# A change to a kernel

A Trainium2 kernel in raw Bass. Each change is traced through the code before it is run; then its result is given, and at the end why.

## The inputs

The reference program's inputs, by name, type and shape:

~~~text
x: float32 [6250, 64]
src: int32 [200000]
dst: int32 [200000]
edge_attr_64: float32 [200000, 64]
L0_gnn_Wl1: float32 [64, 64]
L0_gnn_bl1: float32 [64]
L0_gnn_Wr1: float32 [64, 64]
L0_gnn_br1: float32 [64]
L0_gnn_We1: float32 [64, 64]
L0_gnn_att1: float32 [64]
L0_gnn_bo1: float32 [64]
L0_gnn_Wl2: float32 [64, 64]
L0_gnn_bl2: float32 [64]
L0_gnn_Wr2: float32 [64, 64]
L0_gnn_br2: float32 [64]
L0_gnn_We2: float32 [64, 64]
L0_gnn_att2: float32 [64]
L0_gnn_bo2: float32 [64]
L0_gnn_Wskip: float32 [64, 64]
L0_gnn_bskip: float32 [64]
L1_gnn_eps: float32 []
L1_gnn_W1: float32 [64, 64]
L1_gnn_b1: float32 [64]
L1_gnn_W2: float32 [64, 64]
L1_gnn_b2: float32 [64]
L1_gnn_gamma: float32 [64]
L1_gnn_beta: float32 [64]
L2_gnn_qk_w: float32 [64, 64]
L2_gnn_qk_b: float32 [64]
L2_gnn_v_w: float32 [64, 64]
L2_gnn_v_b: float32 [64]
L2_gnn_o_w: float32 [64, 64]
L2_gnn_o_b: float32 [64]
L2_gnn_ln_g: float32 [64]
L2_gnn_ln_b: float32 [64]
L3_gnn_W1: float32 [64, 128]
L3_gnn_b1: float32 [128]
L3_gnn_W2: float32 [128, 64]
L3_gnn_b2: float32 [64]
~~~

## The kernel

This version passes the check below. Parts that the changes do not touch are left out, as marked.

~~~python
import concourse.bass as bass
from concourse import mybir
from contextlib import ExitStack
import numpy as np
F32 = mybir.dt.float32
BF16 = mybir.dt.bfloat16
I32 = mybir.dt.int32
I16 = mybir.dt.int16
ALU = mybir.AluOpType
ACT = mybir.ActivationFunctionType
AX = mybir.AxisListType
P = 128
# ... lines 13 to 23 left out
TG = 4
# ... lines 25 to 27 left out
HB = 2 * NT
HALF = P // 2
# ... lines 30 to 43 left out
NWC = -(-NW // P)
# ... lines 45 to 58 left out
    def sb(self, name, shape, dt=F32, ctx=None):
        return (ctx or self.ctx).enter_context(self.nc.sbuf_tensor(name, shape, dt))
    def ps(self, name, shape, dt=F32, ctx=None):
        return (ctx or self.ctx).enter_context(self.nc.psum_tensor(name, shape, dt))
    def sem(self, name):
        self.sems.append(self.held.enter_context(self.nc.semaphore(name)))
        return self.sems[-1]
def clear_gone(pool, k):
    for sem in k.gone_sems:
# ... lines 68 to 84 left out
def fill(pe, k, bank, products):
    for _ in range(products):
        pe.matmul(bank[:, 0:P], k.ones[:], k.ident[:], start=True, stop=True)
# ... lines 88 to 91 left out
def layer_norm(nc, k, tag, src, dst, tmp, st, relu_in=False, relu_out=False, add_to=None, filled=0):
# ... lines 93 to 96 left out
    with ExitStack() as own:
# ... lines 98 to 103 left out
        def _(dve):
            for j, (a, z) in enumerate(PARTS):
# ... lines 106 to 113 left out
            for j, (a, z) in enumerate(PARTS):
# ... lines 115 to 130 left out
        def _(act):
# ... lines 132 to 134 left out
            for j, (a, z) in enumerate(PARTS):
# ... lines 136 to 147 left out
def linear(nc, k, tag, h, w_d, width, out, ident, ring=None, rows_d=None, src_d=None, code_d=None):
# ... lines 149 to 151 left out
    last = len(groups) - 1
    with ExitStack() as own:
# ... lines 154 to 198 left out
        def _(act):
            for g, (a, z) in enumerate(groups):
# ... lines 201 to 206 left out
        def _(dve):
# ... lines 208 to 210 left out
            for g, (a, z) in enumerate(groups):
                dve.wait_ge(s_made, g + 1)
                dve.tensor_copy(out[:, a:z, 0:width], made[g % 2][:, 0:z - a, 0:width]).then_inc(s_out, 1)
class Counting:
    def __init__(self, k, ctx):
        sb = lambda n, s, d=F32: k.sb("adj_" + n, s, d, ctx)
        self.low = sb("low", [P, NCH + SPARE])
# ... lines 218 to 224 left out
        self.tiles = sb("tiles", [P, 2, NT, WT, WD], BF16)
class Ring:
    def __init__(self, k, tag, ctx):
        self.rows = k.sb(tag + "_rows", [P, RING, GC, D + 1], F32, ctx)
        self.idx = k.sb(tag + "_idx", [P, RING, GC], I32, ctx)
        sem = lambda n: k.ctx.enter_context(k.nc.semaphore(f"{tag}_{n}"))
# ... lines 231 to 235 left out
def store_rows(sp, ring, rows_d, xlr, s_evacuated):
    for a, z in PIECES:
        sp.wait_ge(s_evacuated, z)
        at = slice(a * TG, min(z * TG, NT))
        sp.dma_start(rows_d.rearrange("(t p) f -> p t f", p=P)[:, at, :], xlr[:, at, 0:D]).then_inc(ring.s_stored, 16)
# ... lines 241 to 255 left out
def store_right(eng, xr_d, xr3, empty_row, s_xr_out, parts, s_part=None):
    for n, (a, z) in enumerate(parts):
# ... lines 258 to 266 left out
def prologue(nc, k, ins, x, h, square, stats, vec, eps_sb, identb, iota_node, turns_sb, dst16_d, code_d, scr_d, mm_d, plan, xlr,
             ring, rows_d, xr_d):
    ident, ones = k.ident, k.ones
# ... lines 270 to 288 left out
    low, key, winbase, iota_lo, iota_key, wtab = (plan.low, plan.key, plan.winbase, plan.iota_lo, plan.iota_key,
# ... lines 290 to 293 left out
    with ExitStack() as own:
        sb = lambda n, sh, d=F32: k.sb("pro_" + n, sh, d, own)
# ... lines 296 to 329 left out
        first = sb("first", [P, NWC])
        last = sb("last", [P, NWC])
# ... lines 332 to 377 left out
        def _(act):
# ... lines 379 to 384 left out
            for j, (a, z) in enumerate(PARTS):
# ... lines 386 to 406 left out
            for level in range(3):
                for j, (a, z) in enumerate(PARTS):
# ... lines 409 to 418 left out
        def _(pe):
# ... lines 420 to 450 left out
            for j, what in enumerate((first, last)):
# ... lines 452 to 456 left out
        def _(pool):
# ... lines 458 to 480 left out
            def left_over(level):
                for j, (a, z) in enumerate(PARTS):
# ... lines 483 to 523 left out
        def edge_keys(dve):
# ... lines 525 to 529 left out
            dve.tensor_copy(low[:, 0:NCH], cond[:].bitcast(I32))
# ... lines 531 to 535 left out
        def normalize(dve):
# ... lines 537 to 543 left out
            for j, (a, z) in enumerate(PARTS):
# ... lines 545 to 599 left out
        def window_search(dve, a):
# ... lines 601 to 604 left out
            dve.tensor_tensor_reduce(junk[:], cond[:], down[:], 1.0, 0.0, ALU.mult, ALU.max, accum_out=first[:, a:a + 1])
# ... lines 606 to 608 left out
        def window_table(dve):
            dve.tensor_scalar(first[:], first[:], -1.0, BIG, ALU.mult, ALU.add)
# ... lines 611 to 614 left out
            dve.tensor_tensor(first[:], first[:], junk[:, 0:NWC], ALU.min)
            dve.drain()
            dve.tensor_tensor(last[:], last[:], first[:], ALU.subtract)
# ... lines 618 to 634 left out
        def _(dve):
# ... lines 636 to 639 left out
            dve.memset(ones[:], 1.0)
# ... lines 641 to 646 left out
            dve.memset(low[:, NCH:], 0.0)
# ... lines 648 to 659 left out
def gat_edges(nc, k, tag, ea_d, src_d, dst16_d, code_d, rows_d, xr_d, we_d, att_d, acc, top, ident,
              iota_node, turns_sb, plan, adj_d, second, xlr, rest, ring):
    names = ("masked", "message", "fifth", "relu", "score", "top", "weight", "turned", "evac", "sum", "acc",
             "topped", "olded")
    s = {n: k.sem(f"{tag}_{n}") for n in names}
    delay = {"masked": 0, "message": 0, "fifth": 0, "relu": 1, "score": 1, "top": 2, "weight": 2, "turned": 2, "evac": 2,
             "sum": 3, "acc": 4, "topped": 3, "olded": 2}
# ... lines 667 to 669 left out
    s_hot = [k.sem(f"{tag}_hot_{x}") for x in ("first", "even", "odd")]
    s_used = [k.sem(f"{tag}_used_{x}") for x in ("first", "even", "odd")]
# ... lines 672 to 684 left out
    with ExitStack() as own:
        sb = lambda n, sh, d=F32: k.sb(f"{tag}_{n}", sh, d, own)
# ... lines 687 to 712 left out
        def _(sp):
# ... lines 714 to 726 left out
            def group_parts(u, first=False):
                g = group_of(sp, pair, group, u)
                if not first:
# ... lines 730 to 732 left out
            def range_parts(u):
# ... lines 734 to 739 left out
                blocks = [sp.snap(half[0], min_val=0, max_val=HB), sp.snap(half[1], min_val=1, max_val=HB - 1)]
                for j in range(2):
                    sp.dma_start(xr[HALF * j:HALF * (j + 1), u, :],
                                 xr_d[bass.ds(blocks[j], 1), :, :]).then_inc(s_ld[u], 16)
# ... lines 744 to 776 left out
        def _(pool):
# ... lines 778 to 780 left out
            def gather(summed, u, filled):
                pool.wait_ge(s_id[u], filled * 32 + 16)
                pool.sem_inc(s_loaded, 1)
                pool.wait_ge(s["sum"], summed)
# ... lines 785 to 792 left out
            with pool.Fori(1, WOVEN) as i:
                for u in range(RING):
                    gather(count("sum", i * RING + u, RING), u, i)
            for u in range(ODD):
                gather(count("sum", WOVEN * RING + u, RING), u, WOVEN)
            freed, gone = pool.alloc_register(tag + "_pool_freed"), pool.alloc_register(tag + "_pool_gone")
            pool.reg_mov(freed, count("sum", TAIL, RING))
# ... lines 800 to 806 left out
        def _(dve):
            dve.sem_inc(s["sum"], FREE + 3)
# ... lines 809 to 850 left out
            def hot(slot, w):
                c = dve.snap(here, min_val=0, max_val=NCH + SPARE - 1)
                dve.tensor_scalar(plan.hot_lo[:, slot, :], plan.iota_lo[:], plan.low[:, bass.ds(c, 1)], None, ALU.is_equal)
# ... lines 854 to 866 left out
            def turn(i, woven):
                tiles = [dve.snap(r, min_val=0, max_val=IDLE) for r in carry]
                for u in range(TURN):
# ... lines 870 to 886 left out
                    dve.wait_ge(s["sum"], count("sum", step, 4))
# ... lines 888 to 909 left out
            def drained(u):
# ... lines 911 to 924 left out
                dve.wait_ge(s["sum"], count("sum", step, 4))
# ... lines 926 to 943 left out
        def _(act):
            for n in ("fifth", "weight", "evac"):
                act.sem_inc(s[n], FREE)
            if second:
                for level in range(3):
                    for j, (a, z) in enumerate(PARTS):
# ... lines 950 to 965 left out
            def visit(step, u, drained=False):
# ... lines 967 to 981 left out
                act.wait_ge(s["sum"], count("sum", step, 4))
# ... lines 983 to 1034 left out
        def _(pe):
# ... lines 1036 to 1061 left out
            def turn(i, woven, first=False):
                visits(i * RING, RING, i, woven, first)
            def visits(first_step, many, filled, woven, first=False, back=None, slot=0):
                for u in range(many):
# ... lines 1066 to 1090 left out
                    if not (first and u < 3):
# ... lines 1092 to 1097 left out
                        last.then_inc(s["sum"], 1)
# ... lines 1099 to 1117 left out
            for u in range(DRAIN):
# ... lines 1119 to 1134 left out
                if u < 3:
# ... lines 1136 to 1141 left out
                    last.then_inc(s["sum"], 1)
                count_edges(TAIL + u, counts[u % 2])
@phase
def gat_merge(nc, k, tag, acc, top, filled=0):
    s_diff, s_exp = k.sem(tag + "_merge_diff"), k.sem(tag + "_merge_exp")
    k.sems.append(k.adjacency_stored[0])
    with ExitStack() as own:
# ... lines 1149 to 1154 left out
        low, high, every = slice(0, HALF), slice(HALF, P), slice(0, P)
# ... lines 1156 to 1164 left out
        def _(dve):
            dve.memset(odd[:], CEIL)
            dve.drain()
            dve.tensor_copy(odd[low, 1:NT], tops[low, 0:NT - 1, 1])
# ... lines 1169 to 1175 left out
            dve.wait_ge(s_exp, 1)
            dve.tensor_tensor(wide[:, :, 0, :], wide[:, :, 0, :], scale(every, 0, 0), ALU.mult)
            dve.tensor_tensor(wide[low, 0:NT - 1, 1, :], wide[low, 0:NT - 1, 1, :], scale(low, 1, 1), ALU.mult)
            dve.tensor_tensor(wide[high, :, 1, :], wide[high, :, 1, :], scale(high, 1, 0), ALU.mult)
            dve.drain()
            dve.tensor_tensor(wide[low, 1:NT, 0, :], wide[low, 1:NT, 0, :], wide[low, 0:NT - 1, 1, :], ALU.add)
            dve.tensor_tensor(wide[high, :, 0, :], wide[high, :, 0, :], wide[high, :, 1, :], ALU.add)
        @block.scalar
        def _(act):
            act.wait_ge(s_diff, 1)
            act.activation(fall[:], fall[:], ACT.Exp).then_inc(s_exp, 1)
        if filled:
            @block.tensor
            def _(pe):
                pe.wait_ge(s_exp, 1)
                fill(pe, k, bank, filled)
def gat_mean(nc, k, acc, out, bias_sb, st, add=None):
# ... lines 1193 to 1207 left out
def propagate(nc, k, tag, adj_d, src, parts, out, deg, scale=None, eps_sb=None, bias=None, out_d=None):
# ... lines 1209 to 1213 left out
    W = 3 * D + 1
# ... lines 1215 to 1217 left out
    with ExitStack() as own:
# ... lines 1219 to 1264 left out
        def _(act):
            act.sem_inc(s_st, 2)
            for level in range(3):
                for j, (a, z) in enumerate(PARTS):
# ... lines 1269 to 1284 left out
        def _(dve):
# ... lines 1286 to 1290 left out
            for level in range(2):
                for j, (a, z) in enumerate(PARTS):
# ... lines 1293 to 1329 left out
def mlp(nc, k, tag, h, wa_d, hid, wb_d, bias_row, out, ident):
# ... lines 1331 to 1334 left out
    last = len(groups) - 1
    with ExitStack() as own:
# ... lines 1337 to 1352 left out
        def _(pe):
# ... lines 1354 to 1360 left out
            def first(g):
# ... lines 1362 to 1380 left out
            for g in range(1, last + 3):
                if g <= last:
                    turn(g)
                if 1 <= g <= last + 1:
                    first(g - 1)
# ... lines 1386 to 1388 left out
        def _(act):
            for g, (a, z) in enumerate(groups):
# ... lines 1391 to 1396 left out
        def _(dve):
# ... lines 1398 to 1406 left out
            for g, (a, z) in enumerate(groups):
# ... lines 1408 to 1417 left out
def batch_norm(nc, k, z, h, x, ones, gb_d):
# ... lines 1419 to 1422 left out
    with ExitStack() as own:
        sb = lambda n, s: k.sb("bn_" + n, s, F32, own)
# ... lines 1425 to 1476 left out
        def _(pe):
            for j in range(2):
                pe.wait_ge(s_sq, j + 1)
                pe.matmul(tot[:, 64 * j:64 * j + D], ones[:], sums[:, j, :], start=True, stop=True).then_inc(s_mm, 1)
            pe.wait_ge(s_row, 1)
            pe.matmul(bp[:, 0:2 * D], ones[0:1, :], row[:].rearrange("o a f -> o (a f)"), start=True, stop=True).then_inc(s_bp, 1)
# ... lines 1483 to 1487 left out
        def _(act):
            for j, (a, b) in enumerate(PARTS):
# ... lines 1490 to 1493 left out
@phase
def keys_and_values(nc, k, h, w_d, keys, values, ident):
    s_w, s_one, s_turned, s_ht, s_keys, s_vals, s_kout, s_vout = (
        k.sem("kv_" + x) for x in ("w", "one", "turned", "ht", "keys", "values", "keys_out", "values_out"))
    groups = tile_groups()
    last = len(groups) - 1
    with ExitStack() as own:
        wk = k.sb("kv_wk", [D + 1, 2, D], F32, own)
        wv = k.sb("kv_wv", [D + 1, D], F32, own)
        ht = k.sb("kv_ht", [D + 1, 2, TG * P], F32, own)
        turned = [k.ps(f"kv_tp{j}", [P, TG * P], F32, own) for j in range(2)]
        kp = [k.ps(f"kv_kp{j}", [P, TG * P], F32, own) for j in range(2)]
        vp = [k.ps(f"kv_vp{j}", [P, 512], F32, own) for j in range(2)]
        block = own.enter_context(nc.Block())
        @block.gpsimd
        def _(pool):
            clear_gone(pool, k)
        @block.sync
        def _(sp):
            for j in range(2):
                sp.dma_start(wk[:, j, :], w_d[:, 0:D]).then_inc(s_w, 16)
            sp.dma_start(wv[:], w_d[:, D:2 * D]).then_inc(s_w, 16)
        @block.tensor
        def _(pe):
            def turn(g):
                a, z = groups[g]
                if g >= 2:
                    pe.wait_ge(s_ht, g - 1)
                for t in range(a, z):
                    op = pe.transpose(turned[g % 2][0:D, (t - a) * P:(t - a + 1) * P], h[:, t, :], ident[:])
                op.then_inc(s_turned, 1)
            def apply(g):
                a, z = groups[g]
                n = (z - a) * P
                pe.wait_ge(s_ht, g + 1)
                if g >= 2:
                    pe.wait_ge(s_kout, g - 1)
                    pe.wait_ge(s_vout, g - 1)
                    pe.nop(nofuse=True)
                pe.matmul(kp[g % 2][:, 0:n], wk[:].rearrange("p a f -> p (a f)"), ht[:, g % 2, 0:n],
                          start=True, stop=True).then_inc(s_keys, 1)
                for t in range(a, z):
                    op = pe.matmul(vp[g % 2][:, (t - a) * D:(t - a + 1) * D], ht[:, g % 2, (t - a) * P:(t - a + 1) * P],
                                   wv[:], start=True, stop=True)
                op.then_inc(s_vals, 1)
            turn(0)
            fill(pe, k, kp[1], 10)
            pe.wait_ge(s_w, 48)
            pe.wait_ge(s_one, 1)
            for g in range(1, last + 1):
                turn(g)
                apply(g - 1)
            apply(last)
        @block.scalar
        def _(act):
            for g, (a, z) in enumerate(groups):
                act.wait_ge(s_turned, g + 1)
                if g >= 2:
                    act.wait_ge(s_vals, g - 1)
                n = (z - a) * P
                act.activation(ht[0:D, g % 2, 0:n], turned[g % 2][0:D, 0:n], ACT.Copy).then_inc(s_ht, 1)
        @block.vector
        def _(dve):
            dve.memset(ht[D:D + 1, :, :], 1.0).then_inc(s_one, 1)
            for g, (a, z) in enumerate(groups):
                n = (z - a) * P
                dve.wait_ge(s_keys, g + 1)
                dve.tensor_copy(keys[:, a:z, :].rearrange("p t n -> p (t n)"), kp[g % 2][:, 0:n]).then_inc(s_kout, 1)
                dve.wait_ge(s_vals, g + 1)
                dve.tensor_copy(values[:, a:z, :].rearrange("p t f -> p (t f)"), vp[g % 2][:, 0:(z - a) * D]
                                ).then_inc(s_vout, 1)
@phase
def attention(nc, k, adj_d, keys, values, out, ident, ones):
    GT = 4
    GROUPS = NT // GT
    LAST = NT - GROUPS * GT
    W = GT * P
    U = 2 * W
    END = NT - 1
    UNITS = END // 2
# ... lines 1574 to 1586 stand in the diff
        fold = k.sb("at_fold", [P, D], F32, own)
        pick = k.sb("at_pick", [P, 1], F32, own)
        five = k.sb("at_five", [P, 1], F32, own)
        minus = k.sb("at_minus", [P, 1], F32, own)
        ask = k.sb("at_ask", [P, 2, GT, P], F32, own)
        adj = k.sb("at_adj", [P, GT, NT * P], BF16, own)
        ex = k.sb("at_ex", [P, ES, GT, 2, P], F32, own)
# ... lines 1594 to 1600 stand in the diff
        sps = [k.ps(f"at_s{j}", [P, U], F32, own) for j in range(2)]
        vps = [k.ps(f"at_v{j}", [P, W], F32, own) for j in range(2)]
        dps = k.ps("at_d", [P, W], F32, own)
        fps = k.ps("at_f", [P, W], F32, own)
        block = own.enter_context(nc.Block())
        @block.gpsimd
        def _(pool):
            clear_gone(pool, k)
        folded = fps[:, 0:GT * (D + 1)].rearrange("p (a f) -> p a f", f=D + 1)
        def units_in(tiles):
            return UNITS if tiles == GT else FEW
        def end_score(tiles):
            return fps[:, W - tiles * P:W]
        def blocks(u, tiles):
            if tiles == GT:
                return [(2 * u + h, h, slice(0, GT)) for h in range(2)]
            return [(2 * GT * u + 2 * q + h, h, slice(q, q + 1)) for q in range(GT) for h in range(2)]
        def turned_unit(bank):
            return bank[:].rearrange("p (h a d) -> p a h d", h=2, d=P)
# ... lines 1620 to 1636 stand in the diff
        def _(sp):
            def group(g, tiles):
                for p in range(NPC):
                    sp.wait_ge(s_weight, units_of(g, (4 * p + 3 if p < NPC - 1 else UNITS) - (UNITS + 1)))
                    at = slice(p * PIECE * P, ((p + 1) * PIECE if p < NPC - 1 else NT) * P)
                    sp.dma_start(adj[:, 0:tiles, at], adj_d[bass.ds(g * GT, tiles), :, at].rearrange("a p f -> p a f")
                                 ).then_inc(s_in[p], 16)
            def ask_next(g, slot, tiles=GT):
                sp.wait_ge(s_score, units_of(g - 2, UNITS))
                sp.nop(nofuse=True)
                sp.dma_start(ask[:, slot, 0:tiles, :], keys[:, bass.ds(g * GT, tiles), :]).then_inc(s_ask[slot], 16)
            for slot in range(2):
                sp.dma_start(ask[:, slot, :, :], keys[:, slot * GT:slot * GT + GT, :]).then_inc(s_ask[slot], 16)
            group(0, GT)
            with sp.Fori(0, GROUPS // 2 - 1) as i:
                ask_next(i * 2 + 2, 0)
                group(i * 2 + 1, GT)
                ask_next(i * 2 + 3, 1)
                group(i * 2 + 2, GT)
            ask_next(GROUPS, 0, LAST)
            group(GROUPS - 1, GT)
            group(GROUPS, LAST)
        @block.tensor
        def _(pe):
            pe.sem_inc(s_score, AHEAD)
            pe.sem_inc(s_value, AHEAD)
            pe.sem_inc(s_ones, AHEAD)
            pe.wait_ge(s_set, 1)
            def score(g, u, tiles, odd):
                if u == UNITS:
                    if tiles == GT:
                        pe.wait_ge(s_out, g + 1)
                    pe.matmul(end_score(tiles), keys[0:D, END, :], ask[0:D, odd, 0:tiles, :].rearrange("p a n -> p (a n)"),
                              start=True, stop=True).then_inc(s_score, 1)
                    return
                if u < 2:
# ... lines 1673 to 1679 stand in the diff
                    pe.wait_ge(s_low, lows_of(g, u - 2))
                for c, h, at in blocks(u, tiles):
                    rows = slice(h * D, h * D + D)
                    last = pe.matmul(sps[u % 2][:, h * W + at.start * P:h * W + at.stop * P], keys[rows, c, :], ask[rows, odd, 0:tiles, :].rearrange("p a n -> p (a n)"),
                                     start=True, stop=True)
                last.then_inc(s_score, 1)
            def value(g, u, tiles, odd):
                w = tiles * P
                if u == 0:
                    pe.wait_ge(s_evac, g + 1)
                pe.wait_ge(s_weight, units_of(g, units_in(tiles) if u == UNITS else u))
                if u == UNITS:
                    for h in range(2):
                        at = slice(h * w // 2, (h + 1) * w // 2)
                        last = pe.matmul(vps[odd][h * D:h * D + D, at], values[:, END, :], wt_end[:, at], start=False, stop=True)
                else:
                    for c, h, at in blocks(u, tiles):
                        last = pe.matmul(vps[odd][h * D:h * D + D, 0:w], values[:, c, :], wt[:, u % WS, at, h, :],
                                         start=(c < 2), stop=False)
                last.then_inc(s_value, 1)
            def total(g, jj, tiles):
# ... lines 1701 to 1716 stand in the diff
                for h in range(4):
                    at = slice(h * w // 4, (h + 1) * w // 4)
                    last = pe.matmul(dps[32 * h:32 * h + 32, at], ones[:, 0:32], wt_end[:, at], start=False, stop=True)
                last.then_inc(s_ones, 1)
# ... lines 1721 to 1727 stand in the diff
                    last = pe.matmul(folded[:, a, D:D + 1], dens[:, at], pick[:], start=True, stop=True)
                last.then_inc(s_fold, 1)
            def close(g, odd):
                for u in range(UNITS + 1 - LAG, UNITS + 1):
                    value(g, u, GT, odd)
            def group(g, turn, tiles, odd, first=False):
                pe.wait_ge(s_ask[odd], turn * 16 + 16)
                n = units_in(tiles)
                for u in range(n):
# ... lines 1737 to 1750 stand in the diff
                score(g, UNITS, tiles, odd)
                if tiles == GT:
                    value(g, UNITS - LAG, tiles, odd)
            group(0, 0, GT, 0, True)
            with pe.Fori(0, GROUPS // 2 - 1) as i:
                group(i * 2 + 1, i, GT, 1)
                group(i * 2 + 2, i + 1, GT, 0)
            group(GROUPS - 1, GROUPS // 2 - 1, GT, 1)
# ... lines 1759 to 1766 stand in the diff
            fill(pe, k, sps[0], 12)
        @block.scalar
        def _(act):
            act.sem_inc(s_exp, AHEAD)
            act.sem_inc(s_low, AHEAD)
            act.sem_inc(s_evac, 2)
            act.wait_ge(s_set, 1)
            def evacuate(g, tiles, odd):
# ... lines 1775 to 1781 stand in the diff
                act.activation(dens[:, 0:w], dps[:, 0:w], ACT.Copy).then_inc(s_evac, 1)
            def direct(g, u):
                act.wait_ge(s_score, units_of(g, u))
                act.wait_ge(s_weight, back(g, u, ES))
                act.activation(ex[:, u % ES, :, :, :], turned_unit(sps[u % 2]), ACT.Exp, scale=1.0 / 8.0).then_inc(s_exp, 1)
            def direct_end(g, tiles):
                act.wait_ge(s_score, units_of(g, units_in(tiles)))
                act.wait_ge(s_weight, units_of(g - 1, UNITS))
                act.activation(ex_end[:, 0:tiles * P], end_score(tiles), ACT.Exp, scale=1.0 / 8.0).then_inc(s_exp, 1)
            def low(g, u):
                act.wait_ge(s_score, units_of(g, u))
                act.wait_ge(s_weight, back(g, u, ES))
                act.activation(ex[:, u % ES, :, :, :], turned_unit(sps[u % 2]), ACT.Relu, bias=five[:], scale=1.0 / 8.0).then_inc(s_low, 1)
            def late(g, u):
# ... lines 1796 to 1810 stand in the diff
            with act.Fori(0, GROUPS // 2 - 1) as i:
# ... lines 1812 to 1830 stand in the diff
            dve.tensor_tensor(fold[:], ident[:, 0:D], ident[:, D:P], ALU.add)
            dve.tensor_reduce(pick[:], ident[:].rearrange("p (a b) -> p a b", b=32)[:, :, 0], AX.X, ALU.add)
            dve.memset(five[:], 5.0)
            dve.memset(minus[:], -5.0)
            dve.drain().then_inc(s_set, 1)
            dve.sem_inc(s_weight, AHEAD)
            dve.sem_inc(s_out, 1)
            dve.sem_inc(s_fold, 1)
            def clip(g, u):
                e = flat(ex[:, u % ES])
                dve.wait_ge(s_exp, directs_of(g, u))
# ... lines 1842 to 1848 stand in the diff
                    return adj[:, :, 2 * u * P:2 * (u + 1) * P]
                return adj[:, 0, 2 * GT * u * P:2 * GT * (u + 1) * P].rearrange("p (q d) -> p q d", q=GT)
            def weigh(g, u, tiles):
                piece = u // 4 if tiles == GT else u
                view = lambda s: s.rearrange("p a h d -> p a (h d)")
# ... lines 1854 to 1859 stand in the diff
                else:
                    dve.wait_ge(s_late, lows_of(g, u) - AHEAD)
                    dve.scalar_tensor_tensor(w, e, HIGH, a, ALU.min, ALU.mult).then_inc(s_weight, 1)
            def weigh_end(g, tiles):
# ... lines 1864 to 1878 stand in the diff
                dve.drain()
                dve.reciprocal(den[:, 1, 0:tiles], den[:, 0, 0:tiles])
                dve.drain()
# ... lines 1882 to 1917 stand in the diff
        @block.vector
        def _(dve):
            if scale is not None:
                dve.tensor_tensor(y[:], y[:], scale[:].unsqueeze(1).to_broadcast([P, NT, D]), ALU.mult)
                dve.drain()
                dve.tensor_tensor(y[:], y[:], shift[:].unsqueeze(1).to_broadcast([P, NT, D]), ALU.add)
                dve.drain()
            dve.tensor_tensor(x[:], x[:], y[:], ALU.add)
@phase
def degree_scale(nc, k, deg, dinv):
    s_d, s_r = k.sem("deg_plus"), k.sem("deg_root")
    with nc.Block() as block:
        @block.gpsimd
        def _(pool):
            clear_gone(pool, k)
        @block.vector
        def _(dve):
            dve.tensor_scalar(deg[:, 0:NT], deg[:, 0:NT], 1.0, None, ALU.add).then_inc(s_d, 1)
            dve.wait_ge(s_r, 1)
            dve.reciprocal(dinv[:, 0:NT], dinv[:, 0:NT])
        @block.scalar
        def _(act):
            act.wait_ge(s_d, 1)
            act.activation(dinv[:, 0:NT], deg[:, 0:NT], ACT.Sqrt).then_inc(s_r, 1)
STAGE = "full"
def build(nc, ins, out_d, stage):
    ctx = ExitStack()
    with ctx:
        k = Kit(nc, ctx)
        dram = lambda n, s, d: nc.dram_tensor(n, s, d).ap()
        rows_d = dram("rows_scr", (NP, ROW), F32)
        xr_d = dram("xr_scr", (HB + 1, HALF, XR), BF16)
        dst16_d = dram("dst16_scr", (EP,), I16)
        code_d = dram("code_scr", (VTAB,), I16)
        scr_d = dram("table_scr", (2 * NGP,), F32)
        mm_d = dram("chunk_scr", (2 * NCC * P,), F32)
        adj_d = dram("adj_scr", (NT, P, NT * P), BF16)
        node = lambda n, c, w=D, d=F32: k.sb(n, [P, NT, w], d, c)
        x = node("x_sb", ctx)
        h = node("h_sb", ctx)
        ident = k.sb("ident", [P, P])
        ones = k.sb("ones", [P, P])
        identb = k.sb("identb", [P, P], BF16)
        iota_node = k.sb("iota_node", [P, HB])
        turns = k.sb("turns", [P, 1], I32)
        stats = k.sb("stats", [P, 4, NT + 1])
        vec = {n: k.sb("v_" + n, [P, D]) for n in ("bo1", "bo2", "ln_g", "ln_b", "gcn_b2")}
        eps_sb = k.sb("v_eps", [P, 1])
        k.ones, k.ident = ones, ident
        def norm(tag, src, dst, **kw):
            with ExitStack() as own:
                layer_norm(nc, k, tag, src, dst, node(tag + "_tmp", own), stats, **kw)
        with ExitStack() as lay:
            plan = Counting(k, lay)
            g = node("g_sb", lay)
            for n in (1, 2):
                tag = f"gat{n}"
                with ExitStack() as edges:
                    acc = k.sb(tag + "_acc", [P, HB, D + 1], F32, edges)
                    xlr = acc[:].rearrange("p b f -> p (b f)")[:, 0:NT * 2 * D].rearrange("p (t f) -> p t f", f=2 * D)
                    ring = Ring(k, tag, edges)
                    if n == 1:
                        prologue(nc, k, ins, x, h, g, stats, vec, eps_sb, identb, iota_node, turns, dst16_d, code_d, scr_d, mm_d,
                                 plan, xlr, ring, rows_d, xr_d)
                    else:
                        linear(nc, k, tag + "_lin", g, ins["wlr2"], 2 * D, xlr, ident, ring, rows_d, ins["src_g"], code_d)
                    top = k.sb(tag + "_top", [P, HB], F32, edges)
                    gat_edges(nc, k, tag, ins["ea"], ins["src_g"], dst16_d.rearrange("(g e) -> g e", e=GE), code_d,
                              rows_d, xr_d, ins[f"we{n}"], ins[f"att{n}"], acc, top, ident, iota_node, turns, plan, adj_d, n - 1,
                              xlr, g, ring)
                    gat_merge(nc, k, tag, acc, top, 66 * (n - 1))
                    if n == 1:
                        gat_mean(nc, k, acc, g, vec["bo1"], stats)
                    else:
                        with ExitStack() as own:
                            skip = node("skip", own)
                            linear(nc, k, "skip", h, ins["wskip"], D, skip, ident)
                            gat_mean(nc, k, acc, g, vec["bo2"], stats, skip)
                if n == 1:
                    if stage == "gat1":
# ... lines 1998 to 2013 left out
        batch_norm(nc, k, z, h, x, ones, ins["gin_gb"])
# ... lines 2015 to 2018 left out
        with ExitStack() as own:
# ... lines 2020 to 2022 left out
            attention(nc, k, adj_d, keys, values, z, ident, ones)
# ... lines 2024 to 2104 left out
~~~

## The check

Each version is built for the chip and then run in the instruction-level simulator with its race detector on. The run must end, and the outputs must be finite and agree with the reference within bounds. A version can fail by a data race, a semaphore race, a deadlock, NaN or inf, wrong values, a read of memory that it has not written, or a refusal by the build. The simulator fills memory that was never written with NaN and refuses most reads of bytes that still belong to an earlier tile. The race detector takes semaphore waits and drains, with what follows from them, as order. Queue order serves between TensorE's matmuls and transposes, except in the row-tile case below; on another engine it does not order a compute instruction's write after an earlier compute instruction's read, whatever the distance. It also counts as data races, when nothing orders them, two engines on one PSUM bank and 32-partition quadrant, reads included; two matmuls from different row tiles of one tiling mode into one bank and quadrant; and two Pool instructions in which different Q7 cores both read or both write the same 16 partitions, the cores being counted from each operand's start partition. A wait on an engine's compute instruction covers its earlier compute instructions. Most reads of SBUF or PSUM bytes last written under another tensor's name are refused, padding included.

## Change 1, to the kernel above

~~~diff
--- before.py
+++ after.py
@@ -1574,13 +1574,13 @@
     FEW = END // (2 * GT)
     PIECE = 8
     NPC = END // PIECE
-    ES, WS, TS = 4, 6, 4
+    ES, WS = 4, 6
     LAG = 4
     AHEAD = 64
     LOW, HIGH = float(np.exp(-5.0)), float(np.exp(5.0))
     s_set, s_ask = k.sem("at_set"), [k.sem(f"at_ask{j}") for j in range(2)]
     s_in = [k.sem(f"at_in{j}") for j in range(NPC)]
-    s_low, s_late, s_sum, s_ones = (k.sem("at_" + n) for n in ("low", "late", "sum", "ones"))
+    s_low, s_late, s_ones = (k.sem("at_" + n) for n in ("low", "late", "ones"))
     s_score, s_exp, s_clip, s_weight, s_value, s_evac, s_fold, s_out = (
         k.sem("at_" + n) for n in ("score", "exp", "clipped", "weight", "value", "evac", "folded", "out"))
     with ExitStack() as own:
@@ -1594,7 +1594,6 @@
         ex_end = k.sb("at_ex_end", [P, W], F32, own)
         wt = k.sb("at_wt", [P, WS, GT, 2, P], F32, own)
         wt_end = k.sb("at_wt_end", [P, W], F32, own)
-        two = k.sb("at_two", [P, TS, GT, 2, P], F32, own)
         sums = k.sb("at_sums", [P, W], F32, own)
         dens = k.sb("at_dens", [P, W], F32, own)
         den = k.sb("at_den", [P, 2, GT], F32, own)
@@ -1620,17 +1619,15 @@
         def flat(unit):
             return unit.rearrange("p a h d -> p (a h d)")
         def is_direct(u):
-            return u % 4 == 3
+            return u % 2 == 1
         def units_of(g, u):
             return g * (UNITS + 1) + (u + 1 + AHEAD)
         def lows_of(g, u):
-            return g * (UNITS // 4 * 3) + ((u // 4 * 3 + u % 4) + 1 + AHEAD)
+            return g * (UNITS // 2) + (u // 2 + 1 + AHEAD)
         def directs_of(g, u):
-            return g * (UNITS // 4 + 1) + (u // 4 + 1 + AHEAD)
-        def sums_of(g, j):
-            return g * (UNITS // 2) + (j + 1)
+            return g * (UNITS // 2 + 1) + (u // 2 + 1 + AHEAD)
         def ones_of(g, jj):
-            return g * (UNITS // 4 + 1) + (jj + 1 + AHEAD)
+            return g * (UNITS // 2 + 1) + (jj + 1 + AHEAD)
         def back(g, u, slots):
             return units_of(g, u - slots) if u >= slots else units_of(g, u + UNITS - slots - (UNITS + 1))
         @block.sync
@@ -1673,7 +1670,7 @@
                     if u == 0:
                         pe.wait_ge(s_low, lows_of(g, UNITS - 2 - UNITS))
                     else:
-                        pe.wait_ge(s_exp, directs_of(g, UNITS - 1) - (UNITS // 4 + 1))
+                        pe.wait_ge(s_exp, directs_of(g, UNITS - 1) - (UNITS // 2 + 1))
                 elif is_direct(u - 2):
                     pe.wait_ge(s_exp, directs_of(g, u - 2))
                 else:
@@ -1701,16 +1698,10 @@
                 w = tiles * P
                 if jj == 0:
                     pe.wait_ge(s_evac, g + 2)
-                if tiles == GT:
-                    pe.wait_ge(s_sum, sums_of(g, 2 * jj + 1))
-                    for i in range(4):
-                        last = pe.matmul(dps[32 * i:32 * i + 32, 0:w], ones[:, 0:32],
-                                         two[:, (2 * jj + i // 2) % TS, :, i % 2, :], start=(jj == 0), stop=False)
-                else:
-                    pe.wait_ge(s_sum, sums_of(g, jj))
-                    for i in range(2 * GT):
-                        last = pe.matmul(dps[32 * (i % 4):32 * (i % 4) + 32, 0:w], ones[:, 0:32],
-                                         two[:, jj % TS, i // 2, i % 2, :], start=(jj == 0 and i < 4), stop=False)
+                for n, (c, h, at) in enumerate(blocks(2 * jj, tiles) + blocks(2 * jj + 1, tiles)):
+                    u = 2 * jj + (n >= len(blocks(0, tiles)))
+                    last = pe.matmul(dps[32 * (n % 4):32 * (n % 4) + 32, 0:w], ones[:, 0:32], wt[:, u % WS, at, h, :],
+                                     start=(jj == 0 and n < 4), stop=False)
                 last.then_inc(s_ones, 1)
             def total_end(tiles):
                 w = tiles * P
@@ -1721,7 +1712,7 @@
             def turn_back(g, tiles):
                 pe.wait_ge(s_evac, g + 3)
                 pe.wait_ge(s_out, g + 1)
-                pe.wait_ge(s_exp, directs_of(g, UNITS if tiles == GT else 4 * (FEW // 4)))
+                pe.wait_ge(s_exp, directs_of(g, UNITS if tiles == GT else FEW))
                 for a in range(tiles):
                     at = slice(a * P, a * P + P)
                     pe.matmul(folded[:, a, 0:D], sums[:, at], fold[:], start=True, stop=True)
@@ -1737,14 +1728,13 @@
                     score(g, u, tiles, odd)
                     if u >= LAG:
                         value(g, u - LAG, tiles, odd)
-                        if tiles == GT and (u - LAG) % 4 == 1 and u - LAG >= 5:
-                            total(g, (u - LAG) // 4 - 1, tiles)
+                        if (u - LAG) % 2 == 1:
+                            total(g, (u - LAG) // 2, tiles)
                     elif not first:
                         value(g - 1, u + UNITS + 1 - LAG, GT, 1 - odd)
-                        if u == 0:
-                            total(g - 1, UNITS // 4 - 2, GT)
+                        if u % 2 == 0:
+                            total(g - 1, UNITS // 2 - 2 + u // 2, GT)
                         if u == LAG - 1:
-                            total(g - 1, UNITS // 4 - 1, GT)
                             total_end(GT)
                     if u == (9 if tiles == GT else n - 1) and not first:
                         turn_back(g - 1, GT)
@@ -1759,8 +1749,8 @@
             group(GROUPS, GROUPS // 2, LAST, 0)
             for u in range(FEW - LAG, FEW):
                 value(GROUPS, u, LAST, 0)
-            for jj in range(FEW // 2):
-                total(GROUPS, jj, LAST)
+                if u % 2 == 1:
+                    total(GROUPS, u // 2, LAST)
             value(GROUPS, UNITS, LAST, 0)
             total_end(LAST)
             turn_back(GROUPS, LAST)
@@ -1775,7 +1765,7 @@
                 w = tiles * P
                 last = UNITS if tiles == GT else FEW
                 act.wait_ge(s_value, units_of(g, last))
-                act.wait_ge(s_ones, ones_of(g, UNITS // 4 if tiles == GT else FEW // 2))
+                act.wait_ge(s_ones, ones_of(g, (UNITS if tiles == GT else FEW) // 2))
                 act.wait_ge(s_fold, g + 1)
                 act.nop(nofuse=True)
                 act.activation(sums[:, 0:w], vps[odd][:, 0:w], ACT.Copy)
@@ -1796,15 +1786,11 @@
                 act.wait_ge(s_low, lows_of(g, u))
                 act.activation(flat(ex[:, u % ES]), flat(ex[:, u % ES]), ACT.Exp, bias=minus[:]).then_inc(s_late, 1)
             def group(g, odd, first=False):
-                for u in range(0, UNITS, 4):
+                for u in range(0, UNITS, 2):
                     low(g, u)
-                    low(g, u + 1)
+                    direct(g, u + 1)
                     late(g, u)
-                    low(g, u + 2)
-                    late(g, u + 1)
-                    direct(g, u + 3)
-                    late(g, u + 2)
-                    if u == 4 and not first:
+                    if u == 2 and not first:
                         evacuate(g - 1, GT, 1 - odd)
                 direct_end(g, GT)
             group(0, 0, True)
@@ -1812,19 +1798,13 @@
                 group(i * 2 + 1, 1)
                 group(i * 2 + 2, 0)
             group(GROUPS - 1, 1)
-            low(GROUPS, 0)
-            low(GROUPS, 1)
-            late(GROUPS, 0)
-            low(GROUPS, 2)
-            late(GROUPS, 1)
-            direct(GROUPS, 3)
-            late(GROUPS, 2)
-            low(GROUPS, 4)
-            evacuate(GROUPS - 1, GT, 1)
-            low(GROUPS, 5)
-            late(GROUPS, 4)
+            for u in range(0, FEW, 2):
+                low(GROUPS, u)
+                direct(GROUPS, u + 1)
+                late(GROUPS, u)
+                if u == 2:
+                    evacuate(GROUPS - 1, GT, 1)
             direct_end(GROUPS, LAST)
-            late(GROUPS, 5)
             evacuate(GROUPS, LAST, 0)
         @block.vector
         def _(dve):
@@ -1842,7 +1822,7 @@
                 dve.tensor_scalar(e, e, HIGH, LOW, ALU.min, ALU.max).then_inc(s_clip, 1)
             def clip_end(g, tiles):
                 e = ex_end[:, 0:tiles * P]
-                dve.wait_ge(s_exp, directs_of(g, UNITS if tiles == GT else 4 * (FEW // 4)))
+                dve.wait_ge(s_exp, directs_of(g, UNITS if tiles == GT else FEW))
                 dve.tensor_scalar(e, e, HIGH, LOW, ALU.min, ALU.max).then_inc(s_clip, 1)
             def near(u, tiles):
                 if tiles == GT:
@@ -1854,6 +1834,7 @@
                 w, e, a = view(wt[:, u % WS]), view(ex[:, u % ES]), near(u, tiles)
                 dve.wait_ge(s_in[piece], g * 16 + 16)
                 dve.wait_ge(s_value, back(g, u, WS))
+                dve.wait_ge(s_ones, ones_of(g, (u - WS) // 2) if u >= WS else ones_of(g - 1, (u + UNITS - WS) // 2))
                 if is_direct(u):
                     dve.wait_ge(s_clip, directs_of(g, u) - AHEAD)
                     dve.tensor_tensor(w, e, a, ALU.mult).then_inc(s_weight, 1)
@@ -1864,15 +1845,10 @@
                 view = lambda s: s[:, 0:tiles * P].rearrange("p (a d) -> p a d", d=P)
                 dve.wait_ge(s_in[NPC - 1], g * 16 + 16)
                 dve.wait_ge(s_value, units_of(g - 1, UNITS))
-                dve.wait_ge(s_ones, ones_of(g - 1, UNITS // 4))
-                dve.wait_ge(s_clip, directs_of(g, UNITS if tiles == GT else 4 * (FEW // 4)) - AHEAD)
+                dve.wait_ge(s_ones, ones_of(g - 1, UNITS // 2))
+                dve.wait_ge(s_clip, directs_of(g, UNITS if tiles == GT else FEW) - AHEAD)
                 dve.tensor_tensor(view(wt_end[:]), view(ex_end[:]), adj[:, 0:tiles, END * P:NT * P], ALU.mult
                                   ).then_inc(s_weight, 1)
-            def join(g, j):
-                dve.wait_ge(s_weight, units_of(g, 2 * j + 1))
-                jj = j // 2
-                dve.wait_ge(s_ones, ones_of(g, jj - 2) if j >= TS else ones_of(g, jj + UNITS // 4 - 2 - (UNITS // 4 + 1)))
-                dve.tensor_tensor(flat(two[:, j % TS]), flat(wt[:, 2 * j % WS]), flat(wt[:, (2 * j + 1) % WS]), ALU.add).then_inc(s_sum, 1)
             def finish(g, tiles):
                 dve.wait_ge(s_fold, g + 2)
                 dve.tensor_scalar(den[:, 0, 0:tiles], folded[:, 0:tiles, D], 1e-30, None, ALU.max)
@@ -1882,36 +1858,24 @@
                 dve.tensor_tensor(out[:, bass.ds(g * GT, tiles), :], folded[:, 0:tiles, 0:D],
                                   den[:, 1, 0:tiles].unsqueeze(2).to_broadcast([P, tiles, D]), ALU.mult).then_inc(s_out, 1)
             def group(g, first=False):
-                for u in range(0, UNITS, 4):
+                for u in range(0, UNITS, 2):
+                    clip(g, u + 1)
                     weigh(g, u, GT)
-                    if u:
-                        join(g, u // 2 - 1)
                     weigh(g, u + 1, GT)
-                    clip(g, u + 3)
-                    weigh(g, u + 2, GT)
-                    join(g, u // 2)
-                    weigh(g, u + 3, GT)
-                    if u == 12 and not first:
+                    if u == 14 and not first:
                         finish(g - 1, GT)
                 clip_end(g, GT)
-                join(g, UNITS // 2 - 1)
                 weigh_end(g, GT)
             group(0, True)
             with dve.Fori(1, GROUPS) as g:
                 group(g)
-            weigh(GROUPS, 0, LAST)
-            weigh(GROUPS, 1, LAST)
-            clip(GROUPS, 3)
-            weigh(GROUPS, 2, LAST)
-            join(GROUPS, 0)
-            weigh(GROUPS, 3, LAST)
-            weigh(GROUPS, 4, LAST)
-            join(GROUPS, 1)
+            for u in range(0, FEW, 2):
+                clip(GROUPS, u + 1)
+                weigh(GROUPS, u, LAST)
+                weigh(GROUPS, u + 1, LAST)
             clip_end(GROUPS, LAST)
-            weigh(GROUPS, 5, LAST)
+            weigh_end(GROUPS, LAST)
             finish(GROUPS - 1, GT)
-            join(GROUPS, 2)
-            weigh_end(GROUPS, LAST)
             finish(GROUPS, LAST)
 def add_wide(nc, k, x, y, scale=None, shift=None, relu=False):
     with nc.Block() as block:
~~~

### Trace

1. The hunks, in order:
 - Constants: `TS`, `s_sum` and the SBUF buffer `two` go.
 - `is_direct` becomes odd units. `lows_of`, `directs_of` and `ones_of` get new strides, and `sums_of` goes.
 - `score`: the wait for u = 1 subtracts `UNITS // 2 + 1`.
 - `total`: reads `wt` instead of `two`, covering two units per call into `dps`. Its `s_sum` wait goes.
 - `turn_back`, `evacuate`, `clip_end`, `weigh_end`: new counts for the end unit.
 - PE `group` and tail: `total` after each odd `value`.
 - ACT `group` and tail: low, direct, late per pair; evacuate after u == 2.
 - `weigh`: a new `s_ones` wait. `join` goes.
 - DVE `group` and tail: a new order, with finish at u == 14 and tail `weigh_end` before `finish(GROUPS - 1)`.

2. Sizes. The old tail handled units 0 to 5, so FEW = 6. If the tail's units cover all of END, END = 6·8 = 48, so NT = 49, UNITS = 24, GROUPS = 12, LAST = 1, NPC = 6. Both 24 % WS = 0 and 24 % ES = 0, so slots line up across groups. SBUF only shrinks. No use of `two`, `s_sum`, `sums_of` or `join` remains.

3. Counts. Per full group there are 12 lows (0, 2, …, 22), 12 directs (1, …, 23) plus the end, and 12 totals plus `total_end`: strides 12, 13, 13, as written. `directs_of(g, 24)` is the 13th and `ones_of(g, 12)` the 13th. In the tail there are lows 0, 2, 4, directs 1, 3, 5 and the end. `directs_of(g, 6)` is the 4th, and `ones_of(g, 3)` the 4th, for totals 0 to 2 and the end. The numbers agree.

4. Is score bank `sps[u % 2]` reused too early? u = 0 waits `lows_of(g, -2)` = 12g + 64, every low of earlier groups, the last being unit 22, the last reader of `sps[0]`. u = 1 waits 13g + 63, which is direct 23 of the group before, the last reader of `sps[1]`. For g = 0 these are 64 and 63, met by AHEAD. From u = 2 on, the parity of u − 2 picks s_low or s_exp correctly.

5. PE totals. At u = 5, value(1) then total(0); at u = 23, value(19) then total(9); then score END and value(20). In the next group, u = 0 gives value(21) and total(10); u = 2 gives value(23) and total(11); u = 3 gives value(24) and `total_end`. Every pair is counted once, in order. In the tail, u = 5 gives total(0), then units 3 and 5 give totals 1 and 2.

6. Without `s_sum`, is `wt` ready when `total` reads it? Each total follows the `value` of its odd unit on the same engine, and that passed `pe.wait_ge(s_weight, units_of(g, ...u))`, which also covers the even unit. The RAW order holds.

7. May DVE overwrite a `wt` slot that `total` still reads? weigh(6) and weigh(7) wait `ones_of(g, 0)`, the total over units 0 and 1. weigh(g, 0) waits `ones_of(g-1, 9)`, units 18 and 19; weigh(g, 5) waits 11, units 22 and 23. For g = 0, u = 4 that is 63, below 64. The tail has u < 6 and takes the second branch. The value reads stay under `back(g, u, WS)`. The new wait closes the slot.

8. `total` operands. For GT, `blocks(2jj) + blocks(2jj+1)` has four entries, u switches at n = 2, and each column quadrant of `dps` gets one product per call, with start only at jj == 0. In the tail there are sixteen entries, u switches at n = 8, and start holds for n < 4. The Trainium skill's PSUM page says a first_mm clears the bank only over the quadrants written, so the four starts do not disturb each other. All use the full 128 rows, hence no row-tile conflict. The moving operand has the same form as in `value`. `pick` sums rows 0, 32, 64, 96, so all blocks enter the denominator.

9. `dps` against evacuation: total(g, 0) waits `s_evac` ≥ g + 2, initial 2 plus evacuations through g − 1. `evacuate` waits for all 25 values and 13 ones, and for `s_fold` before overwriting `sums` and `dens`.

10. Can that evacuation deadlock? PE needs it at u = 5. ACT gives it after low(0), direct(1), late(0), low(2), direct(3), late(2), which need scores 0 to 3 only. The evacuation needs value(24) and `total_end` of g − 1 at PE u = 3, which need `weigh_end(g-1)`, issued before DVE enters group g. Score 5 needs direct(3), already before it on ACT. No cycle.

11. Steady state: weigh(8) needs total(1) at PE u = 7; score 7 needs direct(5), which needs weight 1. clip(9), ahead of weigh(8), needs direct(9), hence score 9 and weight 5. Score 9 needs direct(7), hence weight 3; the PE steps before it need values through 4 and total(1), from weights up to 4. All are earlier on DVE. At u = 9 `turn_back(g-1)` needs `s_out` g, finished in the previous group. finish(g−1) after weigh(15) needs that fold only, and weigh(15) needs PE u = 13. Score END then finds `s_out` g + 1. It progresses.

12. Exponent slots. `ex` has four slots; low and direct wait for weight u − 4, or unit u + 20 of the previous group. `late` waits its own s_low. weigh of an even unit waits s_late, and of an odd one s_clip, which orders the in-place clip on DVE. No same-engine pair is left to queue order.

13. Which waits went with `join`? Its s_weight wait also ordered DVE after its own weighs. Rewrites of `wt` are ordered through PE: s_weight, value, s_value. `den` rewrites are ordered by `turn_back` waiting s_out before raising s_fold. `adj` reloads by SP wait s_weight, whose increments keep unit order. Nothing depended on `join`.

14. Tail and the bank `fps`: score END with tiles = 1 has no s_out wait and writes the bank that holds `folded`. Does it meet the read in `finish(GROUPS - 1)`? DVE runs `clip_end` first, which waits for `direct_end`, itself after that score. So the matmul and ACT's read precede DVE's read. `turn_back(GROUPS)` waits s_out GROUPS + 1 and the 4th exp. The moved `weigh_end` needs group 11's value(24) and ones (PE u = 3), its clip and the last piece of `adj`, so it does not need `finish`. value END waits the 7th weight, now `weigh_end` after weigh 5. Ordered.

15. `weigh` now stacks four waits; the passing `weigh_end` stacks four likewise, with register values. Values: odd units take clip(exp), even ones the Relu form, both already present. More units take a raw exp before the clip, whose range the printed lines do not bound; that is a small remaining risk.

16. No fault was found. The riskiest new access is PE's direct read of `wt` in `total` against the weigh six units later, closed by the new `dve.wait_ge(s_ones, ...)`. The forecast is a pass.

Verdict before the run: it passes the check (chance of passing: 86 in 100).

### Result

The version passed the check. It also gave the right result on a Trainium2 chip.

## Why change 1 passed

A near version deadlocked:

~~~text
DeadlockException: Deadlock detected!
simulate(): machine quiescent with 22 timeline(s) still parked — deadlock:
  Core 0: PE waits for ACT, ACT waits for PE.
  The program has branches, so an instruction said to be still to come may never run.
  Core 0: PE is stuck at I-13196 (Matmult, kernel.py:1703): at_evac (Sem220) is 2 and must be >= 3. ACT I-14386 (Activation, kernel.py:1772) would add 1, but comes 11 instructions after I-14362, where ACT is stuck; 4 more instructions would add to it.
[cut]
~~~

From that version to this one:

~~~diff
--- before.py
+++ after.py
@@ -1733,6 +1733,6 @@
                     elif not first:
                         value(g - 1, u + UNITS + 1 - LAG, GT, 1 - odd)
-                        if u == LAG - 2:
-                            total(g - 1, UNITS // 2 - 1, GT)
+                        if u % 2 == 0:
+                            total(g - 1, UNITS // 2 - 2 + u // 2, GT)
                         if u == LAG - 1:
                             total_end(GT)
@@ -1791,5 +1791,5 @@
                     direct(g, u + 1)
                     late(g, u)
-                    if u == 6 and not first:
+                    if u == 2 and not first:
                         evacuate(g - 1, GT, 1 - odd)
                 direct_end(g, GT)
~~~

The easiest place to break was the ring of waits between PE and ACT around `dps`. At u = 5 PE calls `total(g, 0)`, which waits `s_evac` ≥ g + 2. Only `evacuate(g - 1)` supplies that, and ACT runs it in queue order after its own units.

`if u == 2 and not first:` puts it after `late(g, 2)`, so ACT needs only scores 0 to 3, all issued before PE reaches that wait. The evacuation's own wait, `ones_of(g, 12)`, needs 13 increments. Totals 0 to 9, then 10 and 11 from `UNITS // 2 - 2 + u // 2`, then `total_end` at u = 3 supply them.

The near version evacuated at u == 6, after `low(g, 6)`, which needs score 6; PE issues that only after the blocked total. The message shows PE at `at_evac` 2, needing 3, which is `total(1, 0)`. ACT stands 11 instructions before the evacuating activation, while `evacuate` puts at most five ahead of it, so ACT had not entered it; likely it was at `low(1, 6)`.

The near version also never called total 10: 12 increments instead of 13, leaving the evacuation's wait short. That second fault was not run, the first being met earlier. The rule, waits met only by later queue entries, comes from code and message.

The trace in hindsight. The forecast was right. Step 10 decided it: it sets PE's need at u = 5 against ACT's scores 0 to 3 and finds the evacuation reachable. Step 5 closes the other gap by counting totals 10 and 11 and `total_end` at u = 0, 2 and 3.

One detail of step 11 falls short: `weigh(15)` needs more than PE u = 13, since `clip(15)` ahead of it waits for direct(15), hence score 15 at PE u = 15. The fold for `finish(g - 1)` is issued at u = 9 and score END comes after u = 23, so its conclusion stands. Recounted: `12g + 64` and `13g + 63` in step 4, units 18, 19, 22 and 23 in step 7, and 25 values with 13 ones in step 9 all hold.

Step 2 inferred END = 48 from the old tail's six units, NT itself not being printed. The pass settles step 15's doubt about the raw exponent for the check's inputs, and the chip run gave the right result too.

To carry over. When a change makes totals read a ring directly and moves an accumulator's evacuation, check that everything queued before the evacuation needs only scores issued before the matmul engine's wait for it. Then count the increments its own wait requires, those carried into the next group included.
